# Mamba block, residual and norm, then a top-two mixture of experts

A Trainium2 kernel in raw Bass, and a series of changes to it. Each change is traced through the code, then its result is given.

The kernel cuts the tokens into 8 units of 512 (`UNITS`), alternating between the two batch rows, so unit `k` uses buffers `k % 2`. The first, middle and last units run as straight code and a `Fori` loop on each engine queue, with hand-counted semaphores between queues. For each unit VectorE, ScalarE, TensorE and GpSimd compute the norm, projections, scan, residual and gate, and `place` turns the gate's top two experts into list positions `pos` and row numbers `ids`. `list_rows` on the Pool queue scatters `ids` into the DRAM tensor `row_list`, counted on `s_scat[b]`, and SP later loads that list into `lists`. VectorE plans the expert tiles, Pool gathers token rows from `spill` and scatters expert outputs to `results`, and SP loads them back for the final sum, norm and store.

## The inputs

The reference program's inputs, by name, type and shape:

~~~text
L0_attn_x: float32 [2, 2048, 128]
L0_attn_ln_gamma: float32 [128]
L0_attn_ln_beta: float32 [128]
L0_attn_in_proj_w: float32 [512, 128]
L0_attn_conv_w: float32 [256, 1, 4]
L0_attn_conv_b: float32 [256]
L0_attn_x_proj_w: float32 [96, 256]
L0_attn_dt_proj_w: float32 [256, 64]
L0_attn_dt_proj_b: float32 [256]
L0_attn_A_log: float32 [256, 16]
L0_attn_D: float32 [256]
L0_attn_out_proj_w: float32 [128, 256]
L0_ffn_Wg: float32 [128, 8]
L0_ffn_bg: float32 [8]
L0_ffn_W1: float32 [8, 128, 512]
L0_ffn_b1: float32 [8, 512]
L0_ffn_W2: float32 [8, 512, 128]
L0_ffn_b2: float32 [8, 128]
~~~

## The kernel

This version passes the check below. Parts that the changes do not touch are left out, as marked.

~~~python
from contextlib import ExitStack
import concourse.bass as bass
from concourse import mybir
ALU = mybir.AluOpType
ACT = mybir.ActivationFunctionType
BF16 = mybir.dt.bfloat16
F32 = mybir.dt.float32
U32 = mybir.dt.uint32
AX_X = mybir.AxisListType.X
P = 128
B, L, D = 2, 2048, 128
DI, N, RANK, TAPS = 256, 16, 64, 4
E, H = 8, 512
T = 512
UNITS = B * L // T
TT = T // P
HALVES = DI // P
CH = P // N
QUADS = 8
HK = H // P
NTOK = B * L
MAXT = 2 * NTOK // P + E
LIST = E * NTOK + E * P
LC = LIST // P
ROWS = 2 * NTOK + 2 * E * P
class Unit:
    def __init__(self, i, k):
        self.i, self.k, self.b = i, k, k % 2
    def value(self, per_unit, plus):
        fixed = per_unit * self.k + plus
        if self.i is None:
            return fixed
        assert fixed > 0
        return self.i * (2 * per_unit) + fixed
    def chunk(self, plus=0):
        c = self.k // 2 + plus
        return c if self.i is None else self.i + c
    def next(self):
        return Unit(self.i, self.k + 1)
    def prev(self):
        return Unit(self.i, self.k - 1)
class Tile:
    def __init__(self, i, k):
        self.i, self.k, self.ring = i, k, k % 4
    def value(self, plus, scale=1):
        fixed = scale * (self.k + plus)
        if self.i is None:
            return fixed
        assert fixed > 0
        return self.i * (4 * scale) + fixed
    def dmas(self, plus):
        fixed = 16 * (self.k // 4 + plus)
        return fixed if self.i is None else self.i * 16 + fixed
    def at(self, size=1):
        fixed = self.k * size
        return bass.ds(fixed if self.i is None else self.i * (4 * size) + fixed, size)
    def back(self, lag):
        return Tile(self.i, self.k - lag)
def mamba_moe(nc, consts, spare_rows, spill, row_list, results, x, ln_gamma, ln_beta, in_proj_w, conv_w, conv_b, x_proj_w, dt_proj_w, dt_proj_b,
              A_log, Dskip, out_proj_w, Wg, bg, W1, b1, W2, b2, out):
    with ExitStack() as ctx:
        def sb(name, shape, dt=F32):
            return ctx.enter_context(nc.sbuf_tensor(name, shape, dt))
        def sem(name):
            return ctx.enter_context(nc.semaphore(name))
        def after(eng, semaphore, value):
            if isinstance(value, int) and value <= 0:
                return
            eng.wait_ge(semaphore, value)
        ident = sb("ident", [P, P])
        sel = sb("sel", [96, 4, P], BF16)
        fold = sb("fold", [P, 160])
        wtapT = sb("wtapT", [P, HALVES, TAPS, P])
        wzT = sb("wzT", [P, HALVES, P])
        woutT = sb("woutT", [P, HALVES, D])
        wxpT = sb("wxpT", [P, HALVES, RANK + 2 * N])
        wdtT = sb("wdtT", [RANK, HALVES, P])
        negA = sb("negA", [P, DI * N // P])
        aexp = sb("aexp", [P, DI * N // P])
        gam = sb("gam", [P, 1])
        bet = sb("bet", [P, 1])
        cw = sb("cw", [P, HALVES, TAPS])
        cb = sb("cb", [P, HALVES])
        dtb = sb("dtb", [P, HALVES])
        dsk = sb("dsk", [P, HALVES])
        wg_sb = sb("wg_sb", [P, E])
        bg_rep = sb("bg_rep", [P, E])
        before = sb("before", [P, P], BF16)
        ones = sb("ones", [P, P], BF16)
        w1_sb = sb("w1_sb", [P, E, H])
        w2_sb = sb("w2_sb", [P, E, HK, D])
        minus_half = sb("minus_half", [P, TT])
        kc = sb("kc", [P, CONSTS])
        ids0, ids1, base, thresholds, numbers, rows_of, lane, one8 = [
            kc[:, a:b] for a, b in zip(K_AT[:-1], K_AT[1:])]
        zero1 = sb("zero1", [P, 1])
        zero2 = sb("zero2", [P, 1])
        xin = [sb(f"xin{b}", [P, TT, D]) for b in range(B)]
        hT = [sb(f"hT{b}", [P, T + TAPS - 1]) for b in range(B)]
        uc = [sb(f"uc{b}", [P, HALVES, T]) for b in range(B)]
        sz = [sb(f"sz{b}", [P, HALVES, T]) for b in range(B)]
        Brep = [sb(f"Brep{b}", [P, T]) for b in range(B)]
        Crep = [sb(f"Crep{b}", [P, T]) for b in range(B)]
        dparts = [sb(f"dparts{b}", [96, HALVES * 4, T], BF16) for b in range(B)]
        uparts = [sb(f"uparts{b}", [96, HALVES * 4, T], BF16) for b in range(B)]
        state = sb("state", [P, B, HALVES, 4, 4])
        bst = sb("bst", [P, TT, 6])
        mv = sb("mv", [P, TT, 2])
        veps = sb("veps", [P, TT])
        rstd = sb("rstd", [P, TT])
        xdbl = sb("xdbl", [RANK + 2 * N, T])
        pre = sb("pre", [P, 4, T])
        t1, t2 = pre[:, 0:2, :], pre[:, 2:4, :]
        t3 = sb("t3", [P, HALVES, T])
        xhat = sb("xhat", [P, TT, D])
        t4 = sb("t4", [P, HALVES, T])
        dpart = [sb(f"dpart{p}", [P, HALVES, T], BF16) for p in range(3)]
        upart = [sb(f"upart{p}", [P, HALVES, T], BF16) for p in range(3)]
        decay = sb("decay", [P, 4, T])
        inflow = sb("inflow", [P, 2, T])
        hs = sb("hs", [P, 2, 4, T])
        hc = sb("hc", [P, 2, 4, T])
        scratch = hs[:].rearrange("p a j t -> p (a j t)")
        win_raw = scratch[:, 0:512].rearrange("p (c d) -> p c d", c=4)
        wtap_raw = scratch[:, 512:1536].rearrange("p (h k d) -> p h k d", h=HALVES, k=TAPS)
        wxp_raw = scratch[0:RANK + 2 * N, 1536:1792]
        wdt_raw = scratch[:, 1792:1920].rearrange("p (h r) -> p h r", h=HALVES)
        wout_raw = scratch[:, 1920:2176]
        alog_raw = scratch[0:DI * N // P, 2176:2304]
        yg = sb("yg", [P, HALVES, T])
        xres = sb("xres", [P, TT, D])
        res = sb("res", [P, TT, D])
        cst = sb("cst", [P, TT, 6])
        cmv = sb("cmv", [P, TT, 2])
        cveps = sb("cveps", [P, TT])
        crstd = sb("crstd", [P, TT])
# ... lines 137 to 152 left out
        posf = sb("posf", [P, TT, 2])
        ids = [sb(f"ids{b}", [P, TT, 2]) for b in range(B)]
        pos = [sb(f"pos{b}", [P, TT * 2], U32) for b in range(B)]
        count = sb("count", [P, E])
# ... lines 157 to 195 left out
        bank = [ctx.enter_context(nc.psum_tensor(f"bank{i}", [P, 512], F32)) for i in range(8)]
# ... lines 197 to 204 left out
        s_negA = sem("negA_done")
        s_zero = sem("dve_constants")
        s_x = [sem(f"x_loaded{b}") for b in range(B)]
        s_parts = [sem(f"parts_loaded{b}") for b in range(B)]
# ... lines 209 to 215 left out
        s_pos = sem("list_places")
        s_scat = [sem(f"rows_listed{b}") for b in range(B)]
        s_plan = sem("plan_steps")
        s_lists = sem("lists_loaded")
# ... lines 220 to 287 left out
        GATE = 13
        PLAN = 18
        MUSES = ["oproj", "xnT", "logits", "rank"]
        def tile_of(q, j):
            return 16 * (q // 4) + 4 * j + q % 4
        AHEAD = 12
# ... lines 294 to 303 left out
        def _(sp):
            def passed(semaphore, value):
                after(sp, semaphore, value)
                sp.sem_inc(s_sp, 1)
            def load_x(u):
                passed(s_xh, u.value(1, -1))
                sp.dma_start(xin[u.b][:], x[u.b, bass.ds(u.chunk() * T, T), :].rearrange("(t p) d -> p t d", p=P))\
                    .then_inc(s_x[u.b], 16)
            def load_xres(u):
                passed(s_res, u.value(1, 0))
                sp.dma_start(xres[:], x[u.b, bass.ds(u.chunk() * T, T), :].rearrange("(t p) d -> p t d", p=P))\
                    .then_inc(s_xr, 16)
            def replicate_bc(u):
                passed(s_fd, u.value(8, 6))
                after(sp, s_hc, u.value(8, -8))
                for i in range(CH):
                    sp.dma_start(Brep[u.b][N * i:N * i + N, :], xdbl[RANK:RANK + N, :]).then_inc(s_rep[u.b], 16)
                    sp.dma_start(Crep[u.b][N * i:N * i + N, :], xdbl[RANK + N:, :]).then_inc(s_rep[u.b], 16)
            def stack_part(u, ready, n, part, dst, p):
                sp.wait_ge(ready, u.value(2, n + 1))
                for j in range(4):
                    sp.dma_start(dst[u.b][32 * p:32 * p + 32, j:j + 5:4, :],
                                 part[p][32 * j:32 * j + 32, :, :]).then_inc(s_parts[u.b], 16)
# ... lines 327 to 333 left out
            def spill_xn(u):
                passed(s_xn, u.value(1, 1))
                row = T * u.k if u.i is None else u.i * (2 * T) + T * u.k
                sp.dma_start(spill[bass.ds(row, T), :].rearrange("(t p) d -> p t d", p=P),
                             xn[:]).then_inc(s_spill, 16)
# ... lines 339 to 344 left out
            sp.dma_start(wxp_raw, x_proj_w).then_inc(s_w, 16)
            sp.dma_start(wdt_raw, dt_proj_w.rearrange("(h p) r -> p h r", p=P)).then_inc(s_w, 16)
            sp.dma_start(wout_raw, out_proj_w).then_inc(s_w, 16)
            sp.dma_start(alog_raw, A_log.rearrange("(g i) n -> g (i n)", i=CH)).then_inc(s_w, 16)
            for dst, src in ((gam, ln_gamma), (bet, ln_beta)):
                sp.dma_start(dst[:], src.unsqueeze(1)).then_inc(s_w, 16)
            for dst, src in ((cb, conv_b), (dtb, dt_proj_b), (dsk, Dskip)):
                sp.dma_start(dst[:], src.rearrange("(h p) -> p h", p=P)).then_inc(s_w, 16)
            sp.dma_start(kc[:], consts).then_inc(s_w2, 16)
            sp.dma_start(row_list.rearrange("(c p) a -> c (p a)", p=P), spare_rows).then_inc(s_list, 16)
            sp.dma_start(wg_sb[:], Wg).then_inc(s_w2, 16)
            sp.dma_start(bg_rep[:], bg.partition_broadcast(P)).then_inc(s_w2, 16)
            sp.dma_start(w1_sb[:], W1.rearrange("e d h -> d e h")).then_inc(s_w2, 16)
            sp.dma_start(w2_sb[:], W2.rearrange("e (k p) d -> p e k d", p=P)).then_inc(s_w2, 16)
            few.__exit__(None, None, None)
            sp.wait_ge(s_k, 1)
            zeroed = results.rearrange("(n p a) d -> n p (a d)", p=P, a=16)
            for n in range(zeroed.shape[0]):
                sp.dma_start(zeroed[n], free[:, 0:16 * D]).then_inc(s_zres, 16)
            replicate_bc(first)
            stack_parts(first)
            def unit(u, has_prev, has_next):
                if has_next:
                    load_x(u.next())
                    replicate_bc(u.next())
                if has_prev:
                    spill_xn(u.prev())
                if has_next:
                    stack_parts(u.next())
                load_xres(u)
            unit(first, False, True)
            with sp.Fori(0, (UNITS - 2) // 2) as i:
                for k in (1, 2):
                    unit(Unit(i, k), True, True)
            unit(last, True, False)
            sp.wait_ge(s_hc, 8 * UNITS)
            sp.wait_ge(s_st, 8 * UNITS)
            sp.dma_start(b1_rep, b1.rearrange("e h -> (e h)").partition_broadcast(P)).then_inc(s_bias, 16)
            sp.wait_ge(s_y, 8 * UNITS)
            sp.dma_start(b2_rep, b2.rearrange("e d -> (e d)").partition_broadcast(P)).then_inc(s_bias, 16)
            spill_xn(last)
            for b in range(B):
                sp.wait_ge(s_scat[b], 64 * UNITS)
            by_row = row_list.rearrange("(c p) a -> c (p a)", p=P)
            for n in range(3):
                c = min(P, LC - P * n)
                sp.dma_start(lists[0:c, n, :], by_row[P * n:P * n + c, :]).then_inc(s_lists, 16)
            sp.wait_ge(s_spill, 16 * UNITS + 16)
            sp.wait_ge(s_lod, 2 * UNITS)
            def rows(u, plus=0):
                return bass.ds(plus + (T * u.k if u.i is None else u.i * (2 * T) + T * u.k), T)
            def load_sum(u):
                s_in = c_in[u.b]
                passed(c_2, u.value(1, -1))
                sp.dma_start(xcomb[:, u.b], spill[rows(u), :].rearrange("(t p) d -> p t d", p=P)).then_inc(s_in, 16)
                if u.i is None and u.k == 0:
                    for s_ring in e_sc:
                        sp.wait_ge(s_ring, 4 * MAXT)
                for k in range(2):
                    sp.dma_start(ycomb[:, u.b, k],
                                 results[rows(u, NTOK * k), :].rearrange("(t p) d -> p t d", p=P)).then_inc(s_in, 16)
            def store(u):
                passed(s_fin, u.value(1, 1))
                sp.dma_start(out[u.b, bass.ds(u.chunk() * T, T), :].rearrange("(t p) d -> p t d", p=P),
                             final[:, u.b]).then_inc(s_out, 16)
            load_sum(Unit(None, 0))
            load_sum(Unit(None, 1))
            store(Unit(None, 0))
            with sp.Fori(0, (UNITS - 2) // 2) as i:
                for k in (1, 2):
                    load_sum(Unit(i, k + 1))
                    store(Unit(i, k))
            store(Unit(None, UNITS - 1))
            sp.wait_ge(s_out, 16 * UNITS + 16)
        @block.gpsimd
        def _(pool):
            chain = [0]
            def link(ins):
                chain[0] += 1
                ins.then_inc(s_k, 1)
                pool.wait_ge(s_k, chain[0])
            link(nc.gpsimd.memset(hc[:], 0.0))
            link(nc.gpsimd.memset(ident[:], 0.0))
            link(nc.gpsimd.affine_select(out=ident[:], in_=ident[:], compare_op=ALU.not_equal, fill=1.0, base=0,
                                         pattern=[[-1, P]], channel_multiplier=1))
            link(nc.gpsimd.memset(sel[:], 0.0))
            for p in range(3):
                part = sel[32 * p:32 * p + 32, :, :].rearrange("r m (i n) -> r m i n", i=CH)
                link(nc.gpsimd.affine_select(out=part, in_=part, compare_op=ALU.not_equal, fill=1.0, base=0,
                                             pattern=[[-CH, 4], [-1, CH], [0, N]], channel_multiplier=1))
            link(nc.gpsimd.memset(fold[:], 0.0))
            blocks = fold[:].rearrange("p (m c) -> p m c", c=40)[:, :, 0:CH]
            link(nc.gpsimd.memset(blocks, 1.0))
            link(nc.gpsimd.affine_select(out=blocks, in_=blocks, compare_op=ALU.is_ge, fill=0.0, base=0,
                                         pattern=[[0, 4], [-N, CH]], channel_multiplier=1))
            link(nc.gpsimd.affine_select(out=blocks, in_=blocks, compare_op=ALU.is_ge, fill=0.0, base=N - 1,
                                         pattern=[[0, 4], [N, CH]], channel_multiplier=-1))
            link(nc.gpsimd.memset(minus_half[:], -0.5))
            link(nc.gpsimd.memset(ones[:], 1.0))
            link(nc.gpsimd.memset(before[:], 1.0))
            link(nc.gpsimd.affine_select(out=before[:], in_=before[:], compare_op=ALU.is_gt, fill=0.0, base=0,
                                         pattern=[[1, P]], channel_multiplier=-1))
            def power(out_, in_, ready, value, done):
                pool.wait_ge(ready, value)
                nc.gpsimd.tensor_tensor(out_, in_, minus_half[:], ALU.pow).then_inc(done, 1)
            def times_c(u, q):
                pool.wait_ge(s_sc, u.value(32, 4 * q + 4))
                after(pool, s_y, u.value(8, q - 1))
                if q == 0:
                    pool.wait_ge(s_rep[u.b], u.chunk(1) * 256)
                nc.gpsimd.tensor_tensor(hc[:, q % 2], hs[:, q % 2],
                                        Crep[u.b][:].unsqueeze(1).broadcast_to([P, 4, T]),
                                        ALU.mult).then_inc(s_hc, 1)
            def low_delta(u):
                pool.wait_ge(s_r1, u.value(2, 1))
                pool.wait_ge(s_mid, u.value(2, 1))
                nc.gpsimd.tensor_tensor(dpart[2][:], t1[:], dpart[1][:], ALU.subtract).then_inc(s_lod, 2)
            def carry(n):
                return nc.gpsimd.tensor_tensor(carrier[:, n:n + 1], minus_half[:, 0:1], minus_half[:, 0:1], ALU.mult)
            def list_rows(u, t):
                if t == 0:
                    pool.wait_ge(s_pos, u.value(1, 1))
                    carry(8 + u.b)
                for k in range(2):
                    n = 2 * t + k
                    nc.gpsimd.indirect_dma_start(
                        out=row_list, out_offset=bass.IndirectOffsetOnAxis(ap=pos[u.b][:, n:n + 1], axis=0),
                        in_=ids[u.b][:, t, k:k + 1], in_offset=None).then_inc(s_scat[u.b], 16)
            def unit(u, has_prev, has_next):
                if has_next:
                    power(rstd[:], veps[:], s_fve, u.value(1, 2), s_frs)
                if has_prev:
                    times_c(u.prev(), 7)
                for q in range(QUADS - 1):
                    if has_prev:
                        if q == 2:
                            power(crstd[:], cveps[:], s_cve, u.value(1, 0), s_crs)
                        if q == 6:
                            list_rows(u.prev(), 0)
                    if q == 5 and has_next:
                        low_delta(u.next())
                    times_c(u, q)
                if has_prev:
                    for t in range(1, TT):
                        list_rows(u.prev(), t)
            first, last = Unit(None, 0), Unit(None, UNITS - 1)
            pool.wait_ge(s_list, 16)
            pool.wait_ge(s_zres, 16 * (ROWS // (16 * P)))
            power(rstd[:], veps[:], s_fve, 1, s_frs)
            low_delta(first)
            unit(first, False, True)
            with pool.Fori(0, (UNITS - 2) // 2) as i:
                for k in (1, 2):
                    unit(Unit(i, k), True, True)
            unit(last, True, False)
            times_c(last, 7)
            power(crstd[:], cveps[:], s_cve, UNITS, s_crs)
            for t in range(TT):
                list_rows(last, t)
            def gather(t):
                pool.wait_ge(e_si, t.value(1))
                after(pool, e_xT, t.value(-3))
                after(pool, e_cg, t.value(-3))
                carry(t.ring).then_inc(e_cg, 1)
                nc.gpsimd.indirect_dma_start(
                    out=xg[:, t.ring, :], out_offset=None, in_=spill,
                    in_offset=bass.IndirectOffsetOnAxis(ap=src_now[:, t.ring:t.ring + 1], axis=0)).then_inc(e_g[t.ring], 16)
            def scatter(t):
                pool.wait_ge(e_ob, t.value(1))
                pool.wait_ge(e_di, t.value(1))
                after(pool, e_cs, t.value(-3))
                carry(4 + t.ring).then_inc(e_cs, 1)
                nc.gpsimd.indirect_dma_start(
                    out=results, out_offset=bass.IndirectOffsetOnAxis(ap=dst_now[:, t.ring:t.ring + 1], axis=0),
                    in_=ybuf[:, t.ring, :], in_offset=None).then_inc(e_sc[t.ring], 16)
            def step(n, runs):
                if runs(0):
                    gather(n)
                if runs(7):
                    scatter(n.back(7))
            pool.wait_ge(s_spill, 16 * UNITS + 16)
            pool.wait_ge(s_y, 8 * UNITS)
            tile_steps(pool, step)
            power(frstd[:], fveps[:], s_fv2, 1, s_fr2)
            with pool.Fori(0, (UNITS - 2) // 2) as i:
                for k in (1, 2):
                    power(frstd[:], fveps[:], s_fv2, Unit(i, k).value(1, 1), s_fr2)
            power(frstd[:], fveps[:], s_fv2, UNITS, s_fr2)
        @block.tensor
        def _(pe):
# ... lines 535 to 548 left out
            def front_bank(u, use):
                after(pe, s_fd, u.value(8, use - 1))
                return fbanks[use % 2]
            def xhat_T(u):
                o = front_bank(u, 0)
                pe.wait_ge(s_xh, u.value(1, 1))
                for t in range(TT):
                    ins = nc.tensor.transpose(o[:, P * t:P * t + P], xhat[:, t, :], ident[:])
                ins.then_inc(s_ff, 1)
# ... lines 558 to 564 left out
            def proj_z(u, h):
                o = front_bank(u, 2 + 2 * h)
                nc.tensor.matmul(o[:], wzT[:, h, :], hT[u.b][:, TAPS - 1:]).then_inc(s_ff, 1)
            def proj_x(u):
                o = front_bank(u, 5)
                pe.wait_ge(s_silu, u.value(2, 2))
                for h in range(HALVES):
                    ins = nc.tensor.matmul(o[0:96, :], wxpT[:, h, :], uc[u.b][:, h, :], start=(h == 0), stop=(h == 1))
                ins.then_inc(s_ff, 1)
            def proj_dt(u, h):
                o = front_bank(u, 6 + h)
                pe.wait_ge(s_fd, u.value(8, 6))
                nc.tensor.matmul(o[:], wdtT[:, h, :], xdbl[0:RANK, :]).then_inc(s_ff, 1)
            def replicate(u, g):
                blk, m = 4 * (g // 16) + g % 4, g // 4 % 4
                if g == 0:
                    pe.wait_ge(s_parts[u.b], u.chunk(1) * 384)
                after(pe, s_ex, u.value(32, g - 1))
                nc.tensor.matmul(drep[g % 2][:], sel[:, m, :], dparts[u.b][:, blk, :]).then_inc(s_dr, 1)
# ... lines 584 to 594 left out
            def m_bank(u, use):
                pe.wait_ge(s_md, u.value(4, MUSES.index(use) + 1))
                return mbank
# ... lines 598 to 611 left out
            def logits(u):
                o = m_bank(u, "logits")
                for t in range(TT):
                    ins = nc.tensor.matmul(o[:, E * t:E * t + E], xnT[:, P * t:P * t + P], wg_sb[:])
                ins.then_inc(s_mf, 1)
# ... lines 617 to 631 left out
            def unit(u, has_prev, has_next):
                for g in range(4 * QUADS):
                    replicate(u, g)
                    if g >= 10 and g % 4 == 2:
                        add_states(u, g // 4 - 2)
                    if has_next and g in front:
                        front[g](u.next())
                    if has_prev and g in back:
                        back[g](u.prev())
# ... lines 641 to 657 left out
            def x_T(t):
                pe.wait_ge(e_g[t.ring], t.dmas(1))
                after(pe, e_xe, t.value(-1))
                nc.tensor.transpose(xT_banks[t.ring % 2][:, 0:P], xg[:, t.ring, :], ident[:]).then_inc(e_xT, 1)
# ... lines 662 to 694 left out
        def _(act):
# ... lines 696 to 703 left out
            def filled(u, use):
                act.wait_ge(s_ff, u.value(8, use + 1))
# ... lines 706 to 711 left out
            def u_evac(u, h):
                filled(u, 1 + 2 * h)
                after(act, s_lod, u.value(2, 0))
                after(act, s_lo, u.value(2, 0))
                nc.scalar.activation(pre[:, 2 * h, :], fbanks[1][:], ACT.Identity, bias=cb[:, h:h + 1]).then_inc(s_fd, 1)
            def z_evac(u, h):
                filled(u, 2 + 2 * h)
                nc.scalar.activation(pre[:, 2 * h + 1, :], fbanks[0][:], ACT.Copy).then_inc(s_fd, 1)
# ... lines 720 to 725 left out
            def xdbl_evac(u):
                filled(u, 5)
                after(act, s_rep[1 - u.b], u.prev().chunk(1) * 256 if (u.i is not None or u.k) else 0)
                nc.scalar.copy(xdbl[:], fbanks[1][0:96, :]).then_inc(s_fd, 1)
            def dt_evac(u, h):
                filled(u, 6 + h)
                o = fbanks[h]
                nc.scalar.activation(t1[:, h, :], o[:], ACT.Abs, bias=dtb[:, h:h + 1]).then_inc(s_abs, 1)
                nc.scalar.activation(t4[:, h, :], o[:], ACT.Relu, bias=dtb[:, h:h + 1]).then_inc(s_fd, 1)
            def exponential(u):
                act.wait_ge(s_abs, u.value(2, 2))
                nc.scalar.activation(t1[:], t1[:], ACT.Exp, scale=-1.0).then_inc(s_e, 1)
            def logarithm(u):
                act.wait_ge(s_1pe, u.value(1, 1))
                nc.scalar.activation(t3[:], t2[:], ACT.Ln).then_inc(s_ln, 1)
            def hi_part(u, n):
                if n == 0:
                    after(act, s_parts[1 - u.b], u.prev().chunk(1) * 384 if (u.i is not None or u.k) else 0)
                act.wait_ge((s_delta, s_du)[n], u.value(1, 1))
                nc.scalar.copy((dpart, upart)[n][0][:], (t3, t4)[n][:]).then_inc(s_hi, 1)
            def mid_part(u, n):
                act.wait_ge(s_r1, u.value(2, n + 1))
                nc.scalar.copy((dpart, upart)[n][1][:], (t1, t2)[n][:]).then_inc(s_mid, 1)
            def decays(u, g):
                act.wait_ge(s_dr, u.value(32, g + 1))
                after(act, s_sc, u.value(32, g - 3))
                ch = tile_of(g // 4, g % 4)
                nc.scalar.activation(decay[:, g % 4, :], drep[g % 2][:], ACT.Exp, scale=negA[:, ch:ch + 1]).then_inc(s_ex, 1)
            def xnT_evac(u):
                act.wait_ge(s_mf, u.value(4, 2))
                nc.scalar.copy(xnT[:], mbank[:]).then_inc(s_md, 1)
            def gate_exp(u):
                act.wait_ge(s_gate, u.value(GATE, 2))
                nc.scalar.activation(ex[:], ex[:], ACT.Exp).then_inc(s_gex, 1)
# ... lines 760 to 764 left out
            def unit(u, has_prev, has_next):
                for g in range(4 * QUADS):
                    decays(u, g)
                    if has_next and g in front:
                        front[g](u.next())
                    if has_prev and g in back:
                        back[g](u.prev())
            first, last = Unit(None, 0), Unit(None, UNITS - 1)
            act.wait_ge(s_zero, 3)
            for g in sorted(front):
                front[g](first)
# ... lines 776 to 783 left out
            def x_evac(t):
                act.wait_ge(e_xT, t.value(1))
                after(act, e_h, t.value(-1))
                nc.scalar.copy(xTs[:, t.ring % 2, :], xT_banks[t.ring % 2][:, 0:P]).then_inc(e_xe, 1)
            def gelu(t):
                act.wait_ge(e_hT, t.value(1))
                after(act, e_o, t.value(-1))
                nc.scalar.activation(hTs[:, t.ring % 2, :], hT_banks[t.ring % 2][:], ACT.Gelu).then_inc(e_ge, 1)
            def step(n, runs):
                if runs(3):
                    x_evac(n.back(3))
                if runs(5):
                    gelu(n.back(5))
# ... lines 797 to 799 left out
        def _(dve):
            nc.vector.memset(state[:], 0.0).then_inc(s_zero, 1)
            for b in range(B):
                nc.vector.memset(hT[b][:, T:], 0.0).then_inc(s_zero, 1)
            dve.wait_ge(s_w, 16 * 11)
            for h in range(HALVES):
# ... lines 806 to 827 left out
            def front_stats(u):
                dve.wait_ge(s_x[u.b], u.chunk(1) * 16)
                moments(u, xin[u.b], bst, mv, veps, 1e-6, s_fst, s_fag, s_fve)
            def front_norm(u):
                after(dve, s_ff, u.value(8, -7))
                normalise(u, xhat, xin[u.b], mv, rstd, s_frs, s_xh)
            def one_plus_e(u):
                dve.wait_ge(s_e, u.value(1, 1))
                nc.vector.tensor_scalar(t2[:], t1[:], 1.0, None, ALU.add).then_inc(s_1pe, 1)
# ... lines 837 to 845 left out
            def delta_u(u):
                dve.wait_ge(s_delta, u.value(1, 1))
                nc.vector.tensor_tensor(t4[:], t3[:], uc[u.b][:], ALU.mult).then_inc(s_du, 1)
            def rest(u, n):
                dve.wait_ge(s_hi, u.value(2, n + 1))
                dst, src, part = ((t1, t3, dpart), (t2, t4, upart))[n]
                nc.vector.tensor_tensor(dst[:], src[:], part[0][:], ALU.subtract).then_inc(s_r1, 1)
            def low_du(u):
                dve.wait_ge(s_r1, u.value(2, 2))
                dve.wait_ge(s_mid, u.value(2, 2))
                nc.vector.tensor_tensor(upart[2][:], t2[:], upart[1][:], ALU.subtract).then_inc(s_lo, 2)
            def inflows(u, g):
                dve.wait_ge(s_ur, u.value(32, g + 1))
                if g == 0:
                    dve.wait_ge(s_rep[u.b], u.chunk(1) * 256)
                after(dve, s_sc, u.value(32, g - 1))
                nc.vector.tensor_tensor(inflow[:, g % 2, :], urep[g % 2][:], Brep[u.b][:], ALU.mult).then_inc(s_bu, 1)
            def keep(u, q):
                dve.wait_ge(s_sc, u.value(32, 4 * q + 4))
                nc.vector.tensor_copy(state[:, u.b, q // 4, q % 4, :], hs[:, q % 2, :, T - 1]).then_inc(s_st, 1)
# ... lines 866 to 889 left out
            def norm1(u):
                dve.wait_ge(s_spill, u.value(16, 16))
                normalise(u, xn, res, cmv, crstd, s_crs, s_xn)
            def at(u, n):
                return u.value(GATE, n)
            def gate(u):
# ... lines 896 to 898 left out
                dve.wait_ge(s_md, u.value(4, 4))
                nc.vector.tensor_copy(zero2[:], zero2[:])
                for t in range(TT):
                    ins = nc.vector.max(top[:, t, :], lg[:, t, :])
                ins.then_inc(s_gate, 1)
                dve.wait_ge(s_gate, at(u, 1))
                nc.vector.tensor_tensor(ex[:], top[:], top[:, :, 0:1].broadcast_to([P, TT, E]),
                                        ALU.subtract).then_inc(s_gate, 1)
                for t in range(TT):
                    ins = nc.vector.max_index(topi[:, t, :], top[:, t, :], lg[:, t, :])
                ins.then_inc(s_gate, 1)
                dve.wait_ge(s_gate, at(u, 3))
                nc.vector.tensor_copy(topf[:], topi[:, :, 0:2]).then_inc(s_gate, 1)
                dve.wait_ge(s_gate, at(u, 4))
                for k in range(2):
                    ins = nc.vector.tensor_tensor(oh[:, :, k, :], lane.unsqueeze(1).broadcast_to([P, TT, E]),
                                                  topf[:, :, k:k + 1].broadcast_to([P, TT, E]), ALU.is_equal)
                ins.then_inc(s_oh, 1)
                dve.wait_ge(s_oh, u.value(1, 1))
                nc.vector.tensor_tensor(taken[:], oh[:, :, 0, :], oh[:, :, 1, :], ALU.add).then_inc(s_gate, 1)
            def place(u):
                dve.wait_ge(s_gex, u.value(1, 1))
                nc.vector.reduce_sum(esum[:], ex[:], AX_X).then_inc(s_gate, 1)
                dve.wait_ge(s_gate, at(u, 6))
                nc.vector.reciprocal(erec[:], esum[:]).then_inc(s_gate, 1)
                dve.wait_ge(s_gate, at(u, 7))
                w = 2 * TT
                here = bass.ds(w * u.k if u.i is None else u.i * (2 * w) + w * u.k, w)
                nc.vector.tensor_tensor(probs[:, here].rearrange("p (t k) -> p t k", k=2), ex[:, :, 0:2],
                                        erec[:].unsqueeze(2).broadcast_to([P, TT, 2]), ALU.mult).then_inc(s_gate, 1)
                dve.wait_ge(s_mf, u.value(4, 4))
                counts = mbank[:, 0:(TT + 1) * E].rearrange("p (t e) -> p t e", e=E)
                nc.vector.tensor_tensor(rank[:], counts[:, 0:TT, :], run[:].unsqueeze(1).broadcast_to([P, TT, E]),
                                        ALU.add).then_inc(s_gate, 1)
                dve.wait_ge(s_gate, at(u, 9))
                nc.vector.tensor_tensor(run[:], run[:], counts[:, TT, :], ALU.add).then_inc(s_md, 1)
                for k in range(2):
                    ins = nc.vector.tensor_tensor(masked[:, :, k, :], oh[:, :, k, :], rank[:], ALU.mult)
                ins.then_inc(s_gate, 1)
                dve.wait_ge(s_gate, at(u, 10))
                nc.vector.reduce_sum(posf[:].rearrange("p t k -> p (t k)"), masked[:].rearrange("p t k e -> p (t k) e"),
                                     AX_X).then_inc(s_gate, 1)
                after(dve, s_scat[u.b], u.chunk() * 128)
                nc.vector.tensor_scalar(ids[u.b][:], ids[u.b][:], 2.0 * T, None, ALU.add).then_inc(s_gate, 1)
                dve.wait_ge(s_gate, at(u, 11))
                nc.vector.tensor_copy(pos[u.b][:], posf[:].rearrange("p t k -> p (t k)")).then_inc(s_gate, 1)
                dve.wait_ge(s_gate, at(u, 13))
                dve.sem_inc(s_pos, 1)
            front = {0: front_stats, 1: front_norm, 16: one_plus_e, 18: softplus, 21: delta_u,
                     22: lambda u: rest(u, 0), 23: lambda u: rest(u, 1), 25: low_du}
            back = {6: lambda u: post(u, 1), 8: residual, 13: norm1, 18: gate, 22: place}
            def unit(u, has_prev, has_next):
                for g in range(4 * QUADS):
                    if g == 0:
                        inflows(u, 0)
                    if g < 31:
                        inflows(u, g + 1)
                    if g % 4 == 0 and g > 0:
                        keep(u, g // 4 - 1)
                    scan(u, g)
                    if has_next and g in front:
                        front[g](u.next())
                    if has_prev and g in back:
                        back[g](u.prev())
                    if g == 23:
                        post(u, 0)
                keep(u, QUADS - 1)
            first, last = Unit(None, 0), Unit(None, UNITS - 1)
            nc.vector.memset(zero2[:], 0.0).then_inc(s_zero, 1)
            dve.wait_ge(s_zero, 4)
            dve.sem_inc(s_md, 1)
            dve.sem_inc(s_spill, 16)
            dve.sem_inc(s_out, 16)
            for g in sorted(front):
                front[g](first)
            dve.wait_ge(s_w2, 80)
            nc.vector.tensor_copy(run[:], base).then_inc(s_zero, 1)
            for b in range(B):
                nc.vector.tensor_copy(ids[b][:].rearrange("p t k -> p (t k)"), (ids0, ids1)[b]).then_inc(s_zero, 1)
            dve.wait_ge(s_zero, 7)
            unit(first, False, True)
            with dve.Fori(0, (UNITS - 2) // 2) as i:
                for k in (1, 2):
                    unit(Unit(i, k), True, True)
            unit(last, True, False)
            for g in sorted(back):
                back[g](last)
            planned = [0]
            def plan(ins):
                planned[0] += 1
                ins.then_inc(s_plan, 1)
                dve.wait_ge(s_plan, planned[0])
            dve.wait_ge(s_md, 4 * UNITS + 1)
            plan(nc.vector.tensor_tensor(count[:], run[:], base, ALU.subtract))
            plan(nc.vector.tensor_tensor(over, count[:].unsqueeze(2).broadcast_to([P, E, NTOK // P]),
                                         thresholds.unsqueeze(1).broadcast_to([P, E, NTOK // P]), ALU.is_gt))
            plan(nc.vector.reduce_sum(tiles[:], over, AX_X))
            plan(nc.vector.tensor_tensor_scan(cum[:], one8, tiles[:],
                                              0.0, ALU.mult, ALU.add))
            cums = cum[:].unsqueeze(1).broadcast_to([P, MAXT, E])
            plan(nc.vector.tensor_tensor(past, numbers.unsqueeze(2).broadcast_to([P, MAXT, E]), cums, ALU.is_ge))
            plan(nc.vector.tensor_tensor(pastc, past, cums, ALU.mult))
            plan(nc.vector.reduce_sum(region[:], past, AX_X))
            plan(nc.vector.reduce_max(start[:], pastc, AX_X))
            plan(nc.vector.tensor_tensor(within[:], numbers, start[:], ALU.subtract))
            plan(nc.vector.scalar_tensor_tensor(lrow[:], region[:], float(NTOK // P), within[:], ALU.mult, ALU.add))
            plan(nc.vector.tensor_scalar(expert[:], region[:], float(E - 1), None, ALU.min))
            for n in range(3):
                ins = nc.vector.tensor_scalar(pick[:, n, :], lrow[:], rows_of[:, n:n + 1], None, ALU.is_equal)
            plan(ins)
            plan(nc.vector.tensor_copy(etab[:], expert[:]))
            dve.wait_ge(s_pick, 1)
            plan(nc.vector.tensor_copy(dstf[:], mbank[:, 0:MAXT]))
            plan(nc.vector.tensor_copy(dst_tab[:], dstf[:]))
            plan(nc.vector.tensor_scalar(fix1[:], dstf[:], float(NTOK), -float(NTOK), ALU.is_ge, ALU.mult))
            plan(nc.vector.tensor_scalar(fix2[:], dstf[:], float(2 * NTOK), -float(NTOK), ALU.is_ge, ALU.mult))
            plan(nc.vector.tensor_tensor(fix1[:], fix1[:], fix2[:], ALU.add))
            plan(nc.vector.tensor_tensor(srcf[:], dstf[:], fix1[:], ALU.add))
            plan(nc.vector.tensor_copy(src_tab[:], srcf[:]))
            def source(t):
                after(dve, e_g[t.ring], t.dmas(0))
                nc.vector.tensor_copy(src_now[:, t.ring:t.ring + 1], src_tab[:, t.at()]).then_inc(e_si, 1)
# ... lines 1021 to 1042 left out
            def add_experts(u):
# ... lines 1044 to 1046 left out
                dve.wait_ge(c_p, u.value(1, 1))
                dve.wait_ge(c_in[u.b], u.chunk(1) * 48)
                for k in range(2):
                    for t in range(TT):
# ... lines 1051 to 1056 left out
            def norm2(u):
                after(dve, s_out, u.value(16, 0))
                normalise(u, final[:, u.b], total[:, u.b], fmv, frstd, s_fr2, s_fin)
# ... lines 1060 to 1068 left out
_INS = ["L0_attn_x", "L0_attn_ln_gamma", "L0_attn_ln_beta", "L0_attn_in_proj_w", "L0_attn_conv_w", "L0_attn_conv_b",
        "L0_attn_x_proj_w", "L0_attn_dt_proj_w", "L0_attn_dt_proj_b", "L0_attn_A_log", "L0_attn_D",
        "L0_attn_out_proj_w", "L0_ffn_Wg", "L0_ffn_bg", "L0_ffn_W1", "L0_ffn_b1", "L0_ffn_W2", "L0_ffn_b2"]
K_PARTS = [2 * TT, 2 * TT, E, NTOK // P, MAXT, 3, E, E]
K_AT = [sum(K_PARTS[:n]) for n in range(len(K_PARTS) + 1)]
CONSTS = K_AT[-1]
def kernel(**inputs):
# ... lines 1076 to 1080 left out
    for name in _INS:
        a = np.ascontiguousarray(inputs[name])
        arrays[name] = a
        args.append(nc.dram_tensor(name, a.shape, mybir.dt.from_np(a.dtype), kind="ExternalInput").ap())
    p = np.arange(P)[:, None]
    first_rows = p + P * np.arange(TT).repeat(2)[None] + NTOK * np.tile([0, 1], TT)[None]
    wide = [first_rows - 2 * T, first_rows - T, np.arange(E)[None] * NTOK + 0 * p, np.arange(NTOK // P)[None] * P + 0 * p,
            np.arange(MAXT)[None] + 0 * p, p + P * np.arange(3)[None], np.arange(E)[None] + 0 * p, 1 + 0 * p + np.zeros((1, E))]
    arrays["consts"] = np.concatenate(wide, 1).astype(np.float32)
    c = np.arange(LC)[:, None]
    spare = np.where(c < LC - E, c // (NTOK // P), c - (LC - E) + E)
    arrays["spare_rows"] = (2 * NTOK + P * spare + np.arange(P)[None]).astype(np.float32)
    made = [nc.dram_tensor(n, arrays[n].shape, F32, kind="ExternalInput").ap() for n in ("consts", "spare_rows")]
    spill = nc.dram_tensor("spill", (NTOK, D), F32, kind="Internal").ap()
    row_list = nc.dram_tensor("row_list", (LIST, 1), F32, kind="Internal").ap()
    results = nc.dram_tensor("results", (ROWS, D), F32, kind="Internal").ap()
    out = nc.dram_tensor("out", (B, L, D), F32, kind="ExternalOutput").ap()
# ... lines 1098 to 1101 left out
~~~

## The check

Each version is built for the chip and then run in the instruction-level simulator with its race detector on. The run must end, and the outputs must be finite and agree with the reference within bounds. A version can fail by a data race (a PSUM bank conflict among them), a semaphore race, a deadlock, NaN or inf, wrong values, a read of memory that it has not written, or a refusal by the build. The simulator fills memory that was never written with NaN and refuses most reads of bytes that still belong to an earlier tile.

## Change 1, to the kernel above

~~~diff
--- before.py
+++ after.py
@@ -91,7 +91,7 @@
         w2_sb = sb("w2_sb", [P, E, HK, D])
         minus_half = sb("minus_half", [P, TT])
         kc = sb("kc", [P, CONSTS])
-        ids0, ids1, base, thresholds, numbers, rows_of, lane, one8 = [
+        _, _, base, thresholds, numbers, rows_of, lane, one8 = [
             kc[:, a:b] for a, b in zip(K_AT[:-1], K_AT[1:])]
         zero1 = sb("zero1", [P, 1])
         zero2 = sb("zero2", [P, 1])
@@ -384,7 +384,7 @@
             sp.dma_start(b2_rep, b2.rearrange("e d -> (e d)").partition_broadcast(P)).then_inc(s_bias, 16)
             spill_xn(last)
             for b in range(B):
-                sp.wait_ge(s_scat[b], 64 * UNITS)
+                sp.wait_ge(s_scat[b], 64 * UNITS + 16)
             by_row = row_list.rearrange("(c p) a -> c (p a)", p=P)
             for n in range(3):
                 c = min(P, LC - P * n)
@@ -488,6 +488,8 @@
                     for t in range(1, TT):
                         list_rows(u.prev(), t)
             first, last = Unit(None, 0), Unit(None, UNITS - 1)
+            for b in range(B):
+                nc.gpsimd.dma_start(ids[b][:].rearrange("p t k -> p (t k)"), consts[:, K_AT[b]:K_AT[b + 1]])                    .then_inc(s_scat[b], 16)
             pool.wait_ge(s_list, 16)
             pool.wait_ge(s_zres, 16 * (ROWS // (16 * P)))
             power(rstd[:], veps[:], s_fve, 1, s_frs)
@@ -938,7 +940,7 @@
                 dve.wait_ge(s_gate, at(u, 10))
                 nc.vector.reduce_sum(posf[:].rearrange("p t k -> p (t k)"), masked[:].rearrange("p t k e -> p (t k) e"),
                                      AX_X).then_inc(s_gate, 1)
-                after(dve, s_scat[u.b], u.chunk() * 128)
+                dve.wait_ge(s_scat[u.b], u.chunk() * 128 + 16)
                 nc.vector.tensor_scalar(ids[u.b][:], ids[u.b][:], 2.0 * T, None, ALU.add).then_inc(s_gate, 1)
                 dve.wait_ge(s_gate, at(u, 11))
                 nc.vector.tensor_copy(pos[u.b][:], posf[:].rearrange("p t k -> p (t k)")).then_inc(s_gate, 1)
@@ -973,9 +975,7 @@
                 front[g](first)
             dve.wait_ge(s_w2, 80)
             nc.vector.tensor_copy(run[:], base).then_inc(s_zero, 1)
-            for b in range(B):
-                nc.vector.tensor_copy(ids[b][:].rearrange("p t k -> p (t k)"), (ids0, ids1)[b]).then_inc(s_zero, 1)
-            dve.wait_ge(s_zero, 7)
+            dve.wait_ge(s_zero, 5)
             unit(first, False, True)
             with dve.Fori(0, (UNITS - 2) // 2) as i:
                 for k in (1, 2):
~~~

The starting values of `ids` now come by a Pool DMA from `consts` that adds 16 to `s_scat[b]`, replacing vector copies, with the waits on `s_scat` and `s_zero` adjusted. Two things are to be checked: whether each wait on `s_scat` covers exactly the DMAs it must, the initial load included, and whether `s_zero` reaches 5 only after `run` and the earlier constants are written.

Each `s_scat[b]` now receives 16 from the initial load and 8 × 16 = 128 from each of its four units, 528 in all. `place` waits for `u.chunk() * 128 + 16`: 16 for chunk 0, then 144, 272 and 400. The unit's own `list_rows` cannot add early, because it waits for `s_pos`, raised at the end of the same `place`. Each value is therefore the whole sum issued so far, covering the load and every earlier read of `ids[u.b]`. SP waits for 64 × 8 + 16 = 528, the complete sum. The Trainium skill's page "DMA: Bandwidth & Descriptors" says that the full 16 means a DMA's data has landed, and full sums give that. The load takes columns 0:8 or 8:16 of `consts`, the eight values that `ids[b]` holds per partition.

`s_zero` rises by one for `state`, by two for the `hT` memsets, by one for `zero2`, then by one for the copy into `run`, which follows `dve.wait_ge(s_w2, 80)`. That is five increments, so the wait for 5 needs every one of those writes.

Verdict: it passes the check.

Result: the version passed the check.

## Change 2, on top of change 1

~~~diff
--- before.py
+++ after.py
@@ -384,7 +384,7 @@
             sp.dma_start(b2_rep, b2.rearrange("e d -> (e d)").partition_broadcast(P)).then_inc(s_bias, 16)
             spill_xn(last)
             for b in range(B):
-                sp.wait_ge(s_scat[b], 64 * UNITS + 16)
+                sp.wait_ge(s_scat[b], 64 * UNITS)
             by_row = row_list.rearrange("(c p) a -> c (p a)", p=P)
             for n in range(3):
                 c = min(P, LC - P * n)
~~~

The SP queue's wait on each `s_scat[b]` before it loads `lists` drops from `64 * UNITS + 16` to `64 * UNITS`. Two things are to be checked: whether `s_scat[b]` at `64 * UNITS` implies that every `list_rows` write to `row_list` has landed, and whether any other SP wait before that load orders it behind the last of those writes.

In the version it starts from, `s_scat[b]` gets 16 from the Pool load of `ids[b]`, then 32 `list_rows` DMAs (four units, eight each) of 16, which makes 528. Before the last unit of a row, `place` has waited for 3 × 128 + 16 = 400. The remaining eight DMAs carry the count to 528, and 64 × 8 = 512 is 16 short of it. Seven DMAs suffice to reach 512, and no value says which seven: the Trainium skill's page "DMA: Bandwidth & Descriptors" warns that a later DMA's engine completions can fill the count for an earlier one. One scatter into `row_list` may still be in flight.

Of the other SP waits, `s_hc` at 64 needs `times_c(last, 7)`. Pool issues unit 6's scatters ahead of that, but issue is not completion. Unit 7's scatters are issued only after `times_c(last, 7)` and the final `crstd` power. `s_st`, `s_y` and `s_xn` count compute steps rather than these writes. The wait on `s_scat[0]` is thus ambiguous, and `lists` can read a slot still holding its `spare_rows` value.

Verdict: it fails with a semaphore race.

Result: the version failed with a semaphore race.

~~~text
SemaphoreRace: SP (I-372) waits for semaphore $121 rows_listed0 >= 512, which can be met by Pool (I-787) (incremented it to 416), Pool (I-790) (incremented it to 432), Pool (I-796) (incremented it to 448), Pool (I-799) (incremented it to 464), Pool (I-802) (incremented it to 480), Pool (I-805) (incremented it to 496), Pool (I-808) (incremented it to 512) and also by Pool (I-790) (incremented it to 432), Pool (I-796) (incremented it to 448), Pool (I-799) (incremented it to 464), Pool (I-802) (incremented it to 480), Pool (I-805) (incremented it to 496), Pool (I-808) (incremented it to 512), Pool (I-811) (incremented it to 528): on hardware the wait may pass after either.
~~~

## Change 3, to the kernel above

~~~diff
--- before.py
+++ after.py
@@ -384,7 +384,7 @@
             sp.dma_start(b2_rep, b2.rearrange("e d -> (e d)").partition_broadcast(P)).then_inc(s_bias, 16)
             spill_xn(last)
             for b in range(B):
-                sp.wait_ge(s_scat[b], 64 * UNITS)
+                sp.wait_ge(s_scat[b], 64 * UNITS + 16)
             by_row = row_list.rearrange("(c p) a -> c (p a)", p=P)
             for n in range(3):
                 c = min(P, LC - P * n)
~~~

The SP queue's wait on each `s_scat[b]` before it reads `row_list` into `lists` rises from `64 * UNITS` to `64 * UNITS + 16`. Two things are to be checked: whether the increments to `s_scat[b]` over the whole run add up to at least the new value, and whether every `list_rows` write has landed in `row_list` once the wait passes.

`list_rows(u, t)` issues two DMAs, one for each `k`, each with `.then_inc(s_scat[u.b], 16)`. A unit runs `t` = 0 to 3, so it issues 8 DMAs and adds 128. Pool calls it for `u.prev()` inside units 1 to 7, which covers units 0 to 6, and once more in `list_rows(last, t)` for unit 7. With `b = k % 2`, row 0 owns units 0, 2, 4 and 6 and row 1 the odd ones, so each semaphore ends at 4 × 128 = 512. The starting values of `ids` arrive by `nc.vector.tensor_copy` counted on `s_zero`, and `place` uses the same zero-based count, `u.chunk() * 128`. The new wait asks for 64 × 8 + 16 = 528, which exceeds the sum by 16.

Landing of the writes would follow from 512 already, since that sum needs all 32 DMAs complete. The wait never passes, so this guarantee is never used. Once row 0's last scatter has finished, `s_scat[0]` rests at 512 and SP stays at the first pass of that loop. It issues neither the load of `lists` nor any `store`.

Verdict: it deadlocks.

Result: the version deadlocked.

~~~text
DeadlockException: Deadlock detected!
simulate(): machine quiescent with 15 timeline(s) still parked — deadlock:
  The program has branches, so an instruction said to be still to come may never run.
  Core 0: SP is stuck at I-372 (EventSemaphore, just before kernel.py:391): rows_listed0 (Sem121) is 512 and must be >= 528. Everything found on this core that adds to it has run; PL I-809 (DMACo
~~~
